# A change to a kernel

A Trainium2 kernel in Tile for eight cores. Each change is traced through the code before it is run; then its result is given, and at the end why.

## The inputs

From the reference program:

~~~python
kernel_name = 'mk_perceiver_d1_seqx_r2_d00bf1'
~~~

The reference program's inputs, by name, type and shape, before any split over the cores:

~~~text
x: bfloat16 [1, 512, 512]
ctx_1024: bfloat16 [1, 8192, 512]
L0_xattn_Wq: bfloat16 [512, 512]
L0_xattn_bq: bfloat16 [512]
L0_xattn_Wk: bfloat16 [512, 512]
L0_xattn_bk: bfloat16 [512]
L0_xattn_Wv: bfloat16 [512, 512]
L0_xattn_bv: bfloat16 [512]
L0_xattn_Wo: bfloat16 [512, 512]
L0_xattn_bo: bfloat16 [512]
L0_attn_W_Q: bfloat16 [512, 512]
L0_attn_W_K: bfloat16 [512, 512]
L0_attn_W_V: bfloat16 [512, 512]
L0_attn_W_O: bfloat16 [512, 512]
L0_attn_q_ln_w: bfloat16 [32]
L0_attn_q_ln_b: bfloat16 [32]
L0_attn_k_ln_w: bfloat16 [32]
L0_attn_k_ln_b: bfloat16 [32]
L0_attn_sparse_W_V: bfloat16 [16, 32, 128]
L0_attn_sparse_W_O: bfloat16 [16, 128, 32]
L0_ffn_Wg: bfloat16 [512, 8]
L0_ffn_W1: bfloat16 [8, 512, 1024]
L0_ffn_b1: bfloat16 [8, 1024]
L0_ffn_W2: bfloat16 [8, 1024, 512]
L0_ffn_b2: bfloat16 [8, 512]
~~~

## The kernel

This version passes the check below. Parts that the changes do not touch are left out, as marked.

~~~python
import concourse.bass as bass
import concourse.tile as tile
from concourse import mybir
from concourse.masks import make_identity
from concourse.kernels.custom_comms.mesh import tile_mesh_allgather_device, tile_mesh_alltoall_device
BF = mybir.dt.bfloat16
F32 = mybir.dt.float32
I32 = mybir.dt.int32
ACT = mybir.ActivationFunctionType
OP = mybir.AluOpType
AX = mybir.AxisListType
PSUM = bass.MemoryType.PSUM
GROUPS = [list(range(8))]
ALL = ("core_a", "core_b", "hbm")
def input_shard_spec():
    return {
        "L0_ffn_W1": (ALL, None, None),
        "L0_ffn_b1": (ALL, None),
        "L0_ffn_W2": (ALL, None, None),
    }
def kernel(tc, ins, outs):
    nc = tc.nc
# ... lines 23 to 26 left out
    V, S, T, G, SY = nc.vector, nc.scalar, nc.tensor, nc.gpsimd, nc.sync
    from contextlib import ExitStack
    with ExitStack() as st:
        cst = st.enter_context(tc.tile_pool(name="cst", bufs=1))
        wk = st.enter_context(tc.tile_pool(name="wk", bufs=2))
        w1p = st.enter_context(tc.tile_pool(name="w1p", bufs=1))
        pp = st.enter_context(tc.tile_pool(name="pp", bufs=4))
        ps_s = st.enter_context(tc.tile_pool(name="ps_s", bufs=3, space=PSUM))
        ps_o = st.enter_context(tc.tile_pool(name="ps_o", bufs=1, space=PSUM))
        ps_m = st.enter_context(tc.tile_pool(name="ps_m", bufs=1, space=PSUM))
        S.preload_act_table_set("natural_log_exp_and_others")
        def mm(o, l, r, start=True, stop=True, tp=None):
            T.matmul(o, lhsT=l, rhs=r, start=start, stop=stop, tile_position=tp)
        xs = cst.tile([128, 4, 512], BF, name="xs", tag="E")
        WkT = cst.tile([128, 4, 512], BF, name="WkT")
        WqT = cst.tile([128, 4, 512], BF, name="WqT")
        WvT = cst.tile([128, 4, 512], BF, name="WvT")
        WoT = cst.tile([128, 4, 512], BF, name="WoT")
        WOT = cst.tile([128, 4, 512], BF, name="WOT")
        ctxT = cst.tile([128, 4, 1024], BF, name="ctxT", tag="A")
        def wload(t, n, lo, hi):
            SY.dma_start_transpose(out=t[:, :, lo * 128:hi * 128], in_=ins[n][lo * 128:hi * 128, :])
        def cload(k):
            SY.dma_start_transpose(out=ctxT[:, :, k * 256:(k + 1) * 256],
                                   in_=ctx[0, bass.ds(pid * 1024 + k * 256, 256), :])
# ... lines 52 to 63 left out
        wT = cst.tile([128, 2, 4, 512], BF, name="wT")
        for i, n in enumerate(("L0_attn_W_Q", "L0_attn_W_K")):
            SY.dma_start_transpose(out=wT[:, i], in_=ins[n][:, :])
        idw = cst.tile([128, 512], BF, name="idw")
        V.memset(idw[:], 0.0)
        idb = cst.tile([128, 128], BF, name="idb")
        make_identity(nc, idb[:])
        eps = cst.tile([128, 1], F32, name="eps")
        G.memset(eps[:], 1e-5)
        tiny = cst.tile([64, 1], F32, name="tiny")
        G.memset(tiny[:], 1e-18)
        rowok = cst.tile([64, 1], BF, name="rowok")
# ... lines 76 to 78 left out
        def col4(name, dram, eng):
            t = cst.tile([128, 4], BF, name=name)
            eng.dma_start(out=t[:], in_=dram.rearrange("(c p) -> p c", p=128))
            f = cst.tile([128, 4], F32, name=name + "f")
            G.tensor_copy(f[:], t[:])
            return f
        bq = col4("bq", ins["L0_xattn_bq"], S)
        ones = cst.tile([128, 128], BF, name="ones")
        G.memset(ones[:], 1.0)
        bvf = col4("bv", ins["L0_xattn_bv"], G)
        blk = cst.tile([128, 128], BF, name="blk")
# ... lines 90 to 92 left out
        zero = cst.tile([128, 32], BF, name="zero")
        G.memset(zero[:], 0.0)
        def ln_stats(xin, n, name):
            st6 = wk.tile([n, 6], F32, name=name + "6")
            V.bn_stats(st6[:], xin)
            mv = wk.tile([n, 2], F32, name=name + "mv")
            V.bn_aggr(mv[:], st6[:])
            rs = wk.tile([n, 1], F32, name=name + "rs")
            S.activation(rs[:], mv[:, 1:2], ACT.Ln, bias=eps[:n])
            S.activation(rs[:], rs[:], ACT.Exp, scale=-0.5)
            return mv, rs
        xnT = cst.tile([128, 4, 512], BF, name="xnT", tag="F")
        qT = cst.tile([128, 4, 512], BF, name="qT", tag="C")
        kT = cst.tile([128, 4, 1024], BF, name="kT", tag="D")
        vN = cst.tile([128, 4, 8, 128], BF, name="vN", tag="B")
        snd = cst.tile([128, 4, 8, 128], BF, name="snd")
        rcv = cst.tile([128, 4, 8, 128], BF, name="rcv")
        rdall = cst.tile([128, 4, 64], F32, name="rdall")
        aT = cst.tile([128, 4, 64], BF, name="aT")
        SC = 32 ** -0.5
        def warm(n, rhs=None):
            p = ps_m.tile([128, 512], F32, name="pm")
            for _ in range(n):
                mm(p[:], idw[:, 0:128], idw[:] if rhs is None else rhs)
        def x_tiles():
            xn = [wk.tile([128, 512], BF, name=f"xn{i % 2}") for i in range(4)]
            warm(7)
            sts = {}
            def apply(i):
                mv, rs = sts[i]
                V.tensor_scalar(xn[i][:], xs[:, i, :], mv[:, 0:1], rs[:], OP.subtract, OP.mult)
                pt = ps_s.tile([128, 4, 128], BF, name="sp")
                for c in range(4):
                    T.transpose(pt[:, c, :], xn[i][:, c * 128:(c + 1) * 128], idb[:])
                if i < 2:
                    warm(1)
                return pt
            pts = {}
            sts[0] = ln_stats(xs[:, 0, :], 128, "lx0")
            sts[1] = ln_stats(xs[:, 1, :], 128, "lx1")
            pts[0] = apply(0)
            sts[2] = ln_stats(xs[:, 2, :], 128, "lx2")
            pts[1] = apply(1)
            S.copy(xnT[:, :, 0:128], pts[0][:])
            sts[3] = ln_stats(xs[:, 3, :], 128, "lx3")
            pts[2] = apply(2)
            S.copy(xnT[:, :, 128:256], pts[1][:])
            pts[3] = apply(3)
            V.tensor_copy(xnT[:, :, 256:384], pts[2][:])
            S.copy(xnT[:, :, 384:512], pts[3][:])
        def q_unit(g, pool=ps_m, nm="pm"):
            p = pool.tile([128, 512], F32, name=nm)
            for c in range(4):
                mm(p[:], WqT[:, c, g * 128:(g + 1) * 128], xnT[:, c, :], c == 0, c == 3)
            if g == 0:
                S.activation(qT[:, g, 0:256], p[:, 0:256], ACT.Identity, bias=bq[:, g:g + 1])
                V.tensor_scalar(qT[:, g, 256:512], p[:, 256:512], bq[:, g:g + 1], 0.0, OP.add, OP.bypass)
            else:
                V.tensor_scalar(qT[:, g, :], p[:], bq[:, g:g + 1], 0.0, OP.add, OP.bypass)
        def k_unit(g, hf, lo=0, hi=512, eng="V"):
            ks = slice(hf * 512 + lo, hf * 512 + hi)
            p = ps_m.tile([128, hi - lo], F32, name="pm")
            for c in range(4):
                mm(p[:], WkT[:, c, g * 128:(g + 1) * 128], ctxT[:, c, ks], c == 0, c == 3)
            if eng == "S":
                S.copy(kT[:, g, ks], p[:])
            else:
                V.tensor_copy(kT[:, g, ks], p[:])
        def v_unit(g, lo, hi):
            p = ps_m.tile([128, hi - lo, 128], F32, name="pm")
            for kt in range(lo, hi):
                for c in range(4):
                    mm(p[:, kt - lo, :], ctxT[:, c, kt * 128:(kt + 1) * 128], WvT[:, c, g * 128:(g + 1) * 128], c == 0, c == 3)
            V.tensor_copy(vN[:, g, lo:hi, :], p[:])
        def combine(g):
            p = ps_m.tile([128, 128], F32, name="pm")
            for r in range(8):
                mm(p[:], idb[:], rcv[:, g, r, :], r == 0, r == 7)
            V.reciprocal(rdall[:, g, :], p[:, 64:128])
            V.tensor_tensor(aT[:, g, :], p[:, 0:64], rdall[:, g, :], OP.mult)
        xo = cst.tile([64, 512], BF, name="xo")
        SY.dma_start(out=xo[:], in_=x[0, bass.ds(pid * 64, 64), :])
        bor = cst.tile([1, 512], BF, name="bor")
        SY.dma_start(out=bor[0:1, :], in_=ins["L0_xattn_bo"][:].rearrange("(o d) -> o d", o=1))
        wv = cst.tile([128, 4, 512], BF, name="wv")
        SY.dma_start(out=wv[:], in_=ins["L0_attn_W_V"].rearrange("(g p) d -> p g d", p=128))
        aff = cst.tile([128, 4], BF, name="aff")
# ... lines 180 to 182 left out
        afff = cst.tile([128, 4], F32, name="afff")
        G.tensor_scalar(afff[:, 0:2], aff[:, 0:2], SC, 0.0, OP.mult, OP.bypass)
        G.tensor_copy(afff[:, 2:4], aff[:, 2:4])
        swv = cst.tile([128, 16, 128], BF, name="swv")
        for h in range(4):
            SY.dma_start(out=swv[32 * h:32 * h + 32], in_=ins["L0_attn_sparse_W_V"].rearrange("h j k -> j h k"))
        swo = cst.tile([128, 16, 32], BF, name="swo")
        SY.dma_start(out=swo[:], in_=ins["L0_attn_sparse_W_O"].rearrange("h k d -> k h d"))
        wg = cst.tile([128, 4, 8], BF, name="wg")
        SY.dma_start(out=wg[:], in_=ins["L0_ffn_Wg"].rearrange("(c p) e -> p c e", p=128))
        w1 = cst.tile([128, 4, 1024], BF, name="w1")
        SY.dma_start(out=w1[:], in_=ins["L0_ffn_W1"][0].rearrange("(c p) h -> p c h", p=128))
        w2 = cst.tile([128, 8, 512], BF, name="w2")
        SY.dma_start(out=w2[:], in_=ins["L0_ffn_W2"][0].rearrange("(c p) h -> p c h", p=128))
        b1 = cst.tile([128, 8], BF, name="b1")
        SY.dma_start(out=b1[:], in_=ins["L0_ffn_b1"][0].rearrange("(c p) -> p c", p=128))
        b1f = cst.tile([128, 8], F32, name="b1f")
        G.tensor_copy(b1f[:], b1[:])
        b2 = cst.tile([8, 512], BF, name="b2")
        SY.dma_start(out=b2[:], in_=ins["L0_ffn_b2"][:, :])
        bvr = cst.tile([128, 4, 64], BF, name="bvr")
        for c in range(4):
            G.tensor_scalar(bvr[:, c, :], ones[:, 0:64], bvf[:, c:c + 1], 0.0, OP.mult, OP.bypass)
        U = cst.tile([128, 4, 256], BF, name="U")
        vwb = cst.tile([128, 4, 16], BF, name="vwb")
        owT = cst.tile([128, 32], BF, name="owT")
        Mt = cst.tile([64, 8, 512], BF, name="Mt", tag="B")
        G.memset(vwb[:], 0.0)
        G.memset(owT[:], 0.0)
        pool_work = []
        def halve(src, dst, w):
            pool_work.append(lambda w=w: G.tensor_tensor(dst[:, :, 0:w], src[:, :, 0:w], src[:, :, w:2 * w], OP.add))
            while w > 1:
                w //= 2
                pool_work.append(lambda w=w: G.tensor_tensor(dst[:, :, 0:w], dst[:, :, 0:w], dst[:, :, w:2 * w], OP.add))
        vh = w1p.tile([128, 16, 64], F32, name="below")
        halve(swv[:], vh, 64)
        def fold_v():
            for h in range(4):
                hs = slice(32 * h, 32 * h + 32)
                G.tensor_scalar(vwb[hs, h, :], vh[hs, :, 0], 1.0 / 128, 0.0, OP.mult, OP.bypass)
        pool_work.append(fold_v)
        for i in range(2):
            wh = wT[:, i].rearrange("p c (h d) -> p (c h) d", d=32)
            wm = w1p.tile([128, 64, 16], F32, name=f"wm{i}", tag=("z", "junk")[i])
# ... lines 228 to 233 left out
        def u_unit(c0):
            p = ps_m.tile([128, 2, 4, 64], F32, name="pm")
            for c in range(2):
                for g in range(4):
                    mm(p[:, c, g, :], wv[:, g, (c0 + c) * 128:(c0 + c + 1) * 128], vwb[:].rearrange("p b h -> p (b h)"))
            V.tensor_copy(U[:, c0:c0 + 2, :], p[:].rearrange("p c g h -> p c (g h)"))
        def ow_unit():
            p = ps_m.tile([128, 16], F32, name="pm")
            for j in range(4):
                for h in range(16):
                    mm(p[32 * j:32 * j + 32, h:h + 1], swo[:, h, :], ones[:, 0:1], tp=(0, 32 * j))
            V.tensor_scalar(owT[:, 0:16], p[:], 1.0 / 128, 0.0, OP.mult, OP.bypass)
        def m_unit(r0):
            p = ps_s.tile([64, 2, 512], F32, name="sp")
            for r in (r0, r0 + 1):
                for b in range(2):
                    c, j = divmod(2 * r + b, 4)
                    js = slice(32 * j, 32 * j + 32)
                    mm(p[32 * b:32 * b + 32, r - r0, :], owT[js, :], WOT[js, c, :], tp=(32 * j, 32 * b))
            S.copy(Mt[:, r0:r0 + 2, :], p[:])
        slots = {(0, 0): lambda: (k_unit(0, 0, 256, 512), v_unit(0, 0, 2)), (0, 1): lambda: k_unit(0, 1),
                 (0, 2): lambda: v_unit(0, 2, 4), (0, 3): lambda: q_unit(1), (0, 4): lambda: v_unit(0, 4, 8),
                 (0, 5): lambda: k_unit(1, 0), (0, 6): lambda: v_unit(1, 0, 4), (0, 7): lambda: k_unit(1, 1),
                 (1, 0): lambda: v_unit(1, 4, 8)}
        for g in range(1, 4):
            n = g + 1
            if g < 3:
                for i, u in enumerate((lambda n=n: q_unit(n), lambda n=n: k_unit(n, 0), lambda n=n: k_unit(n, 1),
                                       lambda n=n: v_unit(n, 0, 4), lambda n=n: v_unit(n, 4, 8))):
                    slots[g, 2 + i] = u
                slots[g, 7] = lambda g=g: combine(g - 1)
            else:
                for i, u in enumerate((lambda: u_unit(0), lambda: u_unit(2), lambda: combine(2))):
                    slots[g, 2 + i] = u
        slots[2, 0] = ow_unit
        sps, Ps, st8 = {}, {}, {}
        def scores(t):
            g, kt = divmod(t, 8)
            sps[t] = [ps_s.tile([128, 2, 512], F32, name="sp") for _ in range(2)]
            for j in range(4):
                r0 = 32 * j
                mm(sps[t][j // 2][:, j % 2, :], kT[r0:r0 + 32, g, kt * 128:(kt + 1) * 128], qT[r0:r0 + 32, g, :], tp=(r0, 0))
        def exps(t):
            Ps[t] = pp.tile([128, 4, 512], BF, name="P")
            for hp in range(2):
                S.activation(Ps[t][:, 2 * hp:2 * hp + 2, :], sps[t][hp][:], ACT.Exp, scale=SC)
        def dsum(src, first, last):
            for j in range(4):
                r0 = 32 * j
                mm(st8["pd"][r0:r0 + 32, :], ones[:, 0:32], src[:, j, :], first, last, tp=(0, r0))
        def values(t):
            g, kt = divmod(t, 8)
            if kt == 0:
                st8["po"] = ps_o.tile([128, 512], F32, name="po")
            for j in range(4):
                r0 = 32 * j
                mm(st8["po"][r0:r0 + 32, :], vN[:, g, kt, r0:r0 + 32], Ps[t][:, j, :], kt == 0, kt == 7, tp=(0, r0))
            if g == 3 and kt == 6:
                st8["pd"] = ps_m.tile([128, 512], F32, name="pm")
                dsum(st8["acc"], True, False)
                dsum(Ps[t], False, False)
            elif kt == 7:
                if g < 3:
                    st8["pd"] = ps_m.tile([128, 512], F32, name="pm")
                    dsum(Ps[t - 1], True, False)
                    dsum(st8["acc"], False, False)
                dsum(Ps[t], False, True)
                sv = st8["pd"][:].rearrange("p (s t) -> p s t", s=8)
                if g == 3:
                    S.copy(snd[:, g, :, 64:128], sv)
                else:
                    V.tensor_copy(snd[:, g, :, 64:128], sv)
                V.tensor_copy(snd[:, g, :, 0:64], st8["po"][:].rearrange("p (s t) -> p s t", s=8))
                tile_mesh_alltoall_device(tc, rcv[:, g], snd[:, g], replica_groups=GROUPS)
        def accumulate(t):
            kt = t % 8
            if kt == 1:
                st8["acc"] = w1p.tile([128, 4, 512], BF, name="acc")
                V.tensor_tensor(st8["acc"][:], Ps[t - 1][:], Ps[t][:], OP.add)
            elif 1 < kt < 6:
                V.tensor_tensor(st8["acc"][:], st8["acc"][:], Ps[t][:], OP.add)
        with tc.manual_schedule(engines={mybir.EngineType.PE, mybir.EngineType.Activation, mybir.EngineType.DVE}):
            x_tiles()
        PEQ = tc.manual_schedule(engines={mybir.EngineType.PE})
# ... lines 318 to 321 left out
        for t in range(32):
# ... lines 323 to 325 left out
            if 1 < t < 31:
                values(t - 2)
            if t == 30:
                values(29)
            if t == 31:
                values(30)
            u = slots.get(divmod(t, 8))
            if u:
                u()
# ... lines 335 to 342 left out
        xb = ps_o.tile([64, 512], F32, name="po")
# ... lines 344 to 349 left out
        combine(3)
        mm(xb[:], aT[:, 3, :], WoT[:, 3, :], False, True)
        warm(4)
        def carry(src, name):
            hi = cst.tile([64, 512], BF, name=name + "hi")
            S.copy(hi[:], src[:])
            lo = cst.tile([64, 512], BF, name=name + "lo")
            V.tensor_tensor(lo[:], src[:], hi[:], OP.subtract)
            return hi, lo
        def resume(hi, lo):
            nb = ps_o.tile([64, 512], F32, name="po")
            mm(nb[:], idb[:64, :64], hi[:], True, False)
            mm(nb[:], idb[:64, :64], lo[:], False, False)
            return nb
        def norm_T(src, name, mine):
            mv, rs = ln_stats(src[:], 64, name)
            xc = w1p.tile([64, 512], BF, name="xc")
            V.tensor_scalar(xc[:], src[:], mv[:, 0:1], rs[:], OP.subtract, OP.mult)
            pt = ps_m.tile([128, 4, 64], BF, name="pm")
            for c in range(4):
                T.transpose(pt[:, c, :], xc[:, c * 128:(c + 1) * 128], idb[:64, :64])
            V.tensor_copy(mine[:], pt[:])
        x1T = cst.tile([128, 4, 64], BF, name="x1T")
        qk = w1p.tile([128, 2, 4, 64], BF, name="qk")
        rstd = w1p.tile([128, 2, 256], F32, name="rstd")
        def head_norm(i):
            p2 = ps_s.tile([128, 2, 512], F32, name="sp")
            pq = p2[:, 0, 0:256]
            for g in range(4):
                for c in range(4):
                    mm(pq[:, g * 64:(g + 1) * 64], wT[:, i, c, g * 128:(g + 1) * 128], x1T[:, c, :], c == 0, c == 3)
            sq = wk.tile([128, 256], BF, name="sq")
            S.activation(sq[:], pq, ACT.Square)
            return pq, p2[:, 1, 0:256], sq
        def head_norm2(i, pq, pv, sq):
            mm(pv, blk[:], sq[:])
            S.activation(rstd[:, i], pv, ACT.Ln, bias=eps[:])
            S.activation(rstd[:, i], rstd[:, i], ACT.Exp, scale=-0.5)
            o = qk[:, i].rearrange("p g t -> p (g t)")
            V.scalar_tensor_tensor(o, pq, afff[:, 2 * i:2 * i + 1], rstd[:, i], OP.mult, OP.mult)
            if i == 0:
                V.tensor_scalar(o, o, afff[:, 1:2], 0.0, OP.add, OP.bypass)
        norm_T(xb, "l1", x1T)
        jr = w1p.tile([128, 256], BF, name="jr")
        ok2 = w1p.tile([128, 2], F32, name="ok2")
        rda = rdall[:].rearrange("p g t -> p (g t)")
        hk = head_norm(1)
        V.scalar_tensor_tensor(jr[:], rda, 1e-20, rda, OP.max, OP.is_equal, accum_out=ok2[:, 0:1])
        V.scalar_tensor_tensor(jr[:], rda, 1e20, rda, OP.min, OP.is_equal, accum_out=ok2[:, 1:2])
        okc = w1p.tile([128, 2], BF, name="okc")
        V.tensor_scalar(okc[:], ok2[:], 255.5, 0.0, OP.is_ge, OP.bypass)
        head_norm2(1, *hk)
        pf = ps_m.tile([1, 2], F32, name="pm")
        mm(pf[:], ones[:, 0:1], okc[:])
        fl2 = w1p.tile([1, 2], F32, name="fl2")
        V.tensor_copy(fl2[:], pf[:])
        flag1 = w1p.tile([1, 1], I32, name="flag1")
        V.tensor_scalar(flag1[:], fl2[:, 0:1], fl2[:, 1:2], 255.5, OP.add, OP.is_le)
        ENG1 = [mybir.EngineType.DVE, mybir.EngineType.Activation, mybir.EngineType.PE, mybir.EngineType.SP, mybir.EngineType.Pool]
        bad1 = nc.values_load(flag1[0:1, 0:1], engines=ENG1, min_val=0, max_val=1)
        with tc.If(bad1 > 0):
            qo = w1p.tile([128, 4, 64], BF, name="qo")
            SY.dma_start(out=qo[:], in_=qT[:, :, bass.ds(pid * 64, 64)])
            mo, mn, den, cr, rs16 = (w1p.tile([64, 16], F32, name=f"f{i}") for i in range(5))
            num = w1p.tile([64, 512], F32, name="z")
# ... lines 415 to 417 left out
            W = pp.tile([128, 4, 512], BF, name="P")
            sS = pp.tile([64, 8, 128], F32, name="P")
            Pb = pp.tile([64, 16, 128], BF, name="P")
            PT = pp.tile([128, 2048], BF, name="P")[:, 0:1024].rearrange("p (h q) -> p h q", h=16)
            cn, cT = W[:, 0], W[:, 1].rearrange("p (c k) -> p c k", c=4)
            kc, vc = W[:, 2].rearrange("p (c k) -> p c k", c=4), W[:, 3]
            with tc.For_i(0, 8192, 128) as k0:
                SY.dma_start(out=cn, in_=ctx[0, bass.ds(k0, 128), :])
                pt = ps_m.tile([128, 4, 128], BF, name="pm")
# ... lines 427 to 429 left out
                pk = ps_m.tile([128, 4, 128], F32, name="pm")
# ... lines 431 to 434 left out
                pv = ps_m.tile([128, 512], F32, name="pm")
# ... lines 436 to 438 left out
                ss = [ps_s.tile([64, 2, 4, 128], F32, name="sp") for _ in range(2)]
# ... lines 440 to 456 left out
                pt = ps_m.tile([128, 16, 64], BF, name="pm")
# ... lines 458 to 460 left out
                po = ps_s.tile([64, 16, 32], F32, name="sp")
# ... lines 462 to 468 left out
            ab = w1p.tile([64, 512], BF, name="xc")
            V.tensor_tensor(ab[:].rearrange("p (g j d) -> p j g d", g=4, j=4), num[:].rearrange("p (j g d) -> p j g d", j=4, g=4),
                            den[:].rearrange("p (j g) -> p j g", j=4).unsqueeze(3).broadcast_to([64, 4, 4, 32]), OP.mult)
            pt = ps_m.tile([128, 4, 64], BF, name="pm")
# ... lines 473 to 481 left out
            norm_T(xb, "l1", x1T)
            head_norm2(1, *head_norm(1))
        kE = cst.tile([128, 4, 8, 64], BF, name="kE", tag="E")
        tile_mesh_allgather_device(tc, kE[:], qk[:, 1], "R p g t -> S p g R t", replica_groups=GROUPS)
        p = ps_m.tile([64, 256], F32, name="pm")
        for c in range(4):
            mm(p[:], x1T[:, c, :], U[:, c, :], c == 0, c == 3)
        vm = cst.tile([64, 256], BF, name="vm")
        V.tensor_copy(vm[:], p[:])
        vE = cst.tile([128, 4, 272], BF, name="vE")
        G.memset(vE[:, :, 256:272], 0.0)
        tile_mesh_allgather_device(tc, vE[:, :, 0:256], vm[:], "R (a t) f -> S (R a) t f", {"t": 4, "a": 16}, replica_groups=GROUPS)
        head_norm2(0, *head_norm(0))
        x1c = carry(xb, "x1")
        warm(4)
        zt_ = ps_s.tile([64, 512], F32, name="sp")
        dt_ = ps_m.tile([64, 512], F32, name="pm")
        zn, dn = zt_[:], dt_[:]
# ... lines 500 to 502 left out
        P2 = [pp.tile([128, 2, 16, 64], BF, name="P") for _ in range(2)]
        def ptile(tp):
            for hp in range(2):
                sp = ps_s.tile([128, 2, 512], F32, name="sp")
                for t2 in range(2):
                    for g in range(4):
                        for j2 in range(2):
                            j = 2 * hp + j2
                            js = slice(32 * j, 32 * j + 32)
                            o = t2 * 256 + g * 64
                            mm(sp[:, j2, o:o + 64], kE[js, g].rearrange("p r t -> p (r t)")[:, 2 * tp + t2::4], qk[js, 0, g, :], tp=(32 * j, 0))
                Pv = P2[tp][:].rearrange("p t (g j) q -> p j (t g) q", j=4)[:, 2 * hp:2 * hp + 2]
                S.activation(Pv, sp[:].rearrange("p j (x q) -> p j x q", q=64), ACT.Exp)
        def ztile(t):
            P = P2[t // 2][:, t % 2]
            for h in range(16):
                for b in range(2):
                    bs = slice(32 * b, 32 * b + 32)
                    mm(zn[bs, 32 * h:32 * h + 32], vE[:, t, 16 * h:16 * h + 32], P[:, h, bs], False, t == 3 and h == 15, tp=(0, 32 * b))
        def dtile(t):
            for b in range(2):
                bs = slice(32 * b, 32 * b + 32)
                mm(dn[bs], ones[:, 0:32], P2[t // 2][:, t % 2, :, bs], t == 0, t == 3, tp=(0, 32 * b))
# ... lines 526 to 530 left out
        rd = w1p.tile([64, 512], F32, name="rd2")
        S.activation(rd[:], dn, ACT.Ln)
        S.activation(rd[:], rd[:], ACT.Exp, scale=-1.0)
        okd2 = w1p.tile([64, 2], F32, name="okd2")
        jr2 = w1p.tile([64, 512], BF, name="junk2")
        dsb = w1p.tile([64, 512], F32, name="below")
        V.tensor_copy(dsb[:], dn)
        V.scalar_tensor_tensor(jr2[:], dsb[:], 1e-15, dsb[:], OP.max, OP.is_equal, accum_out=okd2[:, 0:1])
        V.scalar_tensor_tensor(jr2[:], dsb[:], 1e15, dsb[:], OP.min, OP.is_equal, accum_out=okd2[:, 1:2])
        okd = w1p.tile([64, 1], F32, name="okd")
        V.tensor_tensor(okd[:], okd2[:, 0:1], okd2[:, 1:2], OP.add)
        ok = w1p.tile([64, 2], BF, name="ok")
        V.tensor_scalar(ok[:, 0:1], okd[:], 1023.5, 0.0, OP.is_ge, OP.bypass)
        z = w1p.tile([64, 512], F32, name="z")
        V.tensor_tensor(z[:], zn, rd[:], OP.mult)
        _c = [0]
        def col(n=1):
            _c[0] += 1
            return w1p.tile([64, n], F32, name=f"c{_c[0]}")
        NW = 24
        iot, mv, sd, tA, nB, cA, sB, u, r, f, t2, tN, D = (col(*a) for a in ((NW + 1,), (2,), (), (2,), (2,), (2,), (2,), (), (), (), (), (), (2,)))
        G.iota(iot[:], [[1, NW + 1]], 0, 0, allow_small_or_imprecise_dtypes=True)
        junk = w1p.tile([64, 512], F32, name="junk")
        junk2 = w1p.tile([64, 512], BF, name="junk2")
# ... lines 555 to 559 left out
        TGT = 116.0
        def pair(i, lo, width, mean, floor, dst):
            V.scalar_tensor_tensor(tA[:, i:i + 1], sd[:], lo, mean, OP.mult, OP.add)
            V.scalar_tensor_tensor(nB[:, i:i + 1], sd[:], -width, tA[:, i:i + 1], OP.mult, OP.subtract)
            S.activation(junk2[:], z[:], ACT.Sign, bias=nB[:, i:i + 1], accum_out=sB[:, i:i + 1])
            V.tensor_scalar(junk[:], z[:], tA[:, i:i + 1], 0.0, OP.is_ge, OP.add, accum_out=cA[:, i:i + 1])
            V.tensor_scalar(D[:, i:i + 1], sd[:], width, 0.0, OP.mult, OP.bypass)
            V.scalar_tensor_tensor(u[:], sB[:, i:i + 1], -0.5, cA[:, i:i + 1], OP.mult, OP.add)
            V.tensor_scalar(u[:], u[:], 256.0, floor, OP.subtract, OP.max)
            V.reciprocal(r[:], u[:])
            V.scalar_tensor_tensor(f[:], cA[:, i:i + 1], TGT, r[:], OP.subtract, OP.mult)
            V.scalar_tensor_tensor(dst, f[:], D[:, i:i + 1], tA[:, i:i + 1], OP.mult, OP.add)
        pair(0, 0.5, 0.38, mv[:, 0:1], 10.0, t2[:])
        pair(1, -0.05, 0.1, t2[:], 13.0, tN[:])
        for r0 in range(0, 8, 2):
            m_unit(r0)
        cnt = col()
        V.tensor_scalar(junk[:], z[:], tN[:], 0.0, OP.is_ge, OP.add, accum_out=cnt[:])
        below = w1p.tile([64, 512], F32, name="below")
        V.scalar_tensor_tensor(below[:], junk[:], -3e38, z[:], OP.mult, OP.add)
        srt = col(NW + 1)
        V.max(srt[:, 1:9], below[:])
        pos, hot, thr, dev, miss = col(), col(NW + 1), col(), col(), col()
        V.tensor_scalar(pos[:], cnt[:], -1.0, 128.0, OP.mult, OP.add)
        V.tensor_scalar(dev[:], pos[:], -0.5 * NW, 0.0, OP.add, OP.bypass)
        V.tensor_tensor(dev[:], dev[:], dev[:], OP.mult)
        V.tensor_scalar(ok[:, 1:2], dev[:], 0.25 * NW * NW + 0.5, 0.0, OP.is_le, OP.bypass)
        pf2 = ps_m.tile([1, 2], F32, name="pm")
        mm(pf2[:, 0:1], ok[:, 0:1], ones[0:64, 0:1])
        mm(pf2[:, 1:2], ok[:, 1:2], rowok[:])
        V.match_replace(junk[:], srt[:, 1:9], below[:], -3e38)
        V.max(srt[:, 9:17], junk[:])
        fl = w1p.tile([1, 2], F32, name="fl")
        V.tensor_copy(fl[:], pf2[:])
        flag = w1p.tile([1, 2], I32, name="flag")
        V.tensor_scalar(flag[:, 0:1], fl[:, 0:1], 63.5, 0.0, OP.is_le, OP.bypass)
        V.tensor_scalar(flag[:, 1:2], fl[:, 0:1], fl[:, 1:2], 95.5, OP.add, OP.is_le)
        V.tensor_copy(srt[:, 0:1], tN[:])
        V.match_replace(below[:], srt[:, 9:17], junk[:], -3e38)
        V.max(srt[:, 17:25], below[:])
        V.scalar_tensor_tensor(hot[:], iot[:], pos[:], srt[:], OP.is_equal, OP.mult, accum_out=thr[:])
        zrow = cst.tile([64, 8, 64], BF, name="zrow")
# ... lines 602 to 607 left out
        with tc.If(bad2 > 0):
            with tc.If(badd > 0):
                zt = ps_s.tile([64, 512], F32, name="sp")
                with tc.For_i(0, 4, 1) as g:
                    qg = wk.tile([128, 64], BF, name="qg")
                    V.tensor_copy(qg[:], qk[:, 0].rearrange("p g t -> p (g t)")[:, bass.ds(g * 64, 64)])
                    kg = wk.tile([128, 512], BF, name="xn0")
                    V.tensor_copy(kg[:], kE[:].rearrange("p g r t -> p (g r t)")[:, bass.ds(g * 512, 512)])
                    vg = wk.tile([128, 4, 80], BF, name="vg")
                    V.tensor_copy(vg[:], vE[:, :, bass.ds(g * 64, 80)])
                    for j in range(4):
                        js = slice(32 * j, 32 * j + 32)
                        sp = ps_s.tile([64, 512], F32, name="sp")
                        mm(sp[:], qg[js, :], kg[js, :], tp=(32 * j, 0))
                        nm, dh = wk.tile([64, 1], F32, name="nm"), wk.tile([64, 1], F32, name="dh")
                        V.tensor_reduce(nm[:], sp[:], AX.X, OP.max)
                        V.tensor_scalar(nm[:], nm[:], -1.0, 0.0, OP.mult, OP.bypass)
                        Pf = pp.tile([64, 512], F32, name="P")
                        S.activation(Pf[:], sp[:], ACT.Exp, bias=nm[:], accum_out=dh[:])
                        V.reciprocal(dh[:], dh[:])
                        Pn = pp.tile([64, 512], BF, name="P")
                        V.tensor_scalar(Pn[:], Pf[:], dh[:], 0.0, OP.mult, OP.bypass)
                        pt = ps_m.tile([128, 4, 64], BF, name="pm")
                        for t in range(4):
                            T.transpose(pt[:, t, :], Pn[:, t::4], idb[:64, :64])
                        PT = wk.tile([128, 4, 64], BF, name="PT")
# ... lines 634 to 646 left out
        zall = cst.tile([64, 8, 64], BF, name="zall")
        tile_mesh_alltoall_device(tc, zall[:], zrow[:], replica_groups=GROUPS)
        xb = resume(*x1c)
        warm(6)
        for rr in range(8):
            mm(xb[:], zall[:, rr, :], Mt[:, rr, :], False, rr == 7)
        warm(5)
        x2m = cst.tile([128, 4, 64], BF, name="x2m")
        norm_T(xb, "l2", x2m)
        x2e = cst.tile([128, 4, 8, 64], BF, name="x2e", tag="F")
        tile_mesh_allgather_device(tc, x2e[:], x2m[:], "R p c t -> S p c R t", replica_groups=GROUPS)
        p = ps_m.tile([64, 8], F32, name="pm")
        for c in range(4):
            mm(p[:], x2m[:, c, :], wg[:, c, :], c == 0, c == 3)
        x2c = carry(xb, "x2")
        lg = wk.tile([64, 8], F32, name="lg")
        V.tensor_copy(lg[:], p[:])
        warm(6)
        m8 = wk.tile([64, 8], F32, name="m8")
        V.max(m8[:], lg[:])
        nm1 = wk.tile([64, 1], F32, name="nm1")
        V.tensor_scalar(nm1[:], m8[:, 0:1], -1.0, 0.0, OP.mult, OP.bypass)
        gt = wk.tile([64, 8], F32, name="gt")
        S.activation(gt[:], lg[:], ACT.Exp, bias=nm1[:])
        mk = wk.tile([64, 8], F32, name="mk")
        V.tensor_scalar(mk[:], lg[:], m8[:, 1:2], 0.0, OP.is_ge, OP.bypass)
        V.tensor_tensor(gt[:], gt[:], mk[:], OP.mult)
        gs = wk.tile([64, 1], F32, name="gs")
        V.tensor_reduce(gs[:], gt[:], AX.X, OP.add)
        V.reciprocal(gs[:], gs[:])
        gw = wk.tile([64, 8], BF, name="gw")
        V.tensor_scalar(gw[:], gt[:], gs[:], 0.0, OP.mult, OP.bypass)
        gsel = w1p.tile([64, 4, 8, 16], BF, name="gsel")
# ... lines 680 to 682 left out
        gS = cst.tile([128, 4, 64], BF, name="gS")
        gT = cst.tile([8, 64], BF, name="gT")
        def gate_T():
            pt = ps_m.tile([128, 5, 64], BF, name="pm")
            for i in range(4):
                T.transpose(pt[:, i, :], gsel[:, i].rearrange("t e a -> t (e a)"), idb[:64, :64])
            T.transpose(pt[0:8, 4, :], gw[:], idb[:64, :64])
            V.tensor_copy(gS[:], pt[:, 0:4, :])
            V.tensor_copy(gT[:], pt[0:8, 4, :])
        hT = cst.tile([128, 8, 4, 8, 16], BF, name="hT", tag="B")
        for m in range(8):
            p = ps_s.tile([128, 512], F32, name="sp")[:]
# ... lines 695 to 702 left out
            if m == 3:
                gate_T()
            if m == 6:
                xb = resume(*x2c)
                mm(xb[:], gT[:], b2[:], False, False)
        ys = cst.tile([128, 4, 512], BF, name="ys", tag="C")
        yr = cst.tile([128, 4, 512], BF, name="yr", tag="D")
        for i in range(4):
            p = ps_s.tile([128, 512], F32, name="sp")[:]
# ... lines 712 to 724 left out
        for i in range(4):
            mm(xb[:], gS[:, i, :], yr[:, i, :], False, i == 3)
        PEQ.__exit__(None, None, None)
        fo = cst.tile([64, 512], BF, name="fo")
        V.tensor_copy(fo[:, 0:256], xb[:, 0:256])
        S.copy(fo[:, 256:512], xb[:, 256:512])
        fa = cst.tile([64, 8, 512], BF, name="fa", tag="A")
# ... lines 732 to 734 left out
~~~

## The check

Each version is built for the chip and then run in the instruction-level simulator with its race detector on. The run must end, and the outputs must be finite and agree with the reference within bounds. A version can fail by a data race, a semaphore race, a deadlock, NaN or inf, wrong values, a read of memory that it has not written, or a refusal by the build. The simulator fills memory that was never written with NaN and refuses most reads of bytes that still belong to an earlier tile. Tile gives a tile its slot at its first write; tiles of one tag take their slots in the order in which the code first writes them, while other ready work may be reordered; a deadlock over slots is found when the kernel is built.

## Change 1, to the kernel above

~~~diff
--- before.py
+++ after.py
@@ -108,10 +108,11 @@
         snd = cst.tile([128, 4, 8, 128], BF, name="snd")
         rcv = cst.tile([128, 4, 8, 128], BF, name="rcv")
         rdall = cst.tile([128, 4, 64], F32, name="rdall")
+        ok2 = cst.tile([128, 4], F32, name="ok2")
         aT = cst.tile([128, 4, 64], BF, name="aT")
         SC = 32 ** -0.5
-        def warm(n, rhs=None):
-            p = ps_m.tile([128, 512], F32, name="pm")
+        def warm(n, rhs=None, pool=None):
+            p = (pool or ps_m).tile([128, 512], F32, name="sp" if pool else "pm")
             for _ in range(n):
                 mm(p[:], idw[:, 0:128], idw[:] if rhs is None else rhs)
         def x_tiles():
@@ -124,7 +125,7 @@
                 pt = ps_s.tile([128, 4, 128], BF, name="sp")
                 for c in range(4):
                     T.transpose(pt[:, c, :], xn[i][:, c * 128:(c + 1) * 128], idb[:])
-                if i < 2:
+                if i != 2:
                     warm(1)
                 return pt
             pts = {}
@@ -170,6 +171,12 @@
                 mm(p[:], idb[:], rcv[:, g, r, :], r == 0, r == 7)
             V.reciprocal(rdall[:, g, :], p[:, 64:128])
             V.tensor_tensor(aT[:, g, :], p[:, 0:64], rdall[:, g, :], OP.mult)
+            for lo, src in ((0, rdall[:, 0:3]), (2, rdall[:, 3:4])):
+                if g == 2 + lo // 2:
+                    src = src.rearrange("p g t -> p (g t)")
+                    jr = wk.tile([128, 192], BF, name="jr")[:, 0:src.shape[1]]
+                    V.scalar_tensor_tensor(jr, src, 1e-20, src, OP.max, OP.is_equal, accum_out=ok2[:, lo:lo + 1])
+                    V.scalar_tensor_tensor(jr, src, 1e20, src, OP.min, OP.is_equal, accum_out=ok2[:, lo + 1:lo + 2])
         xo = cst.tile([64, 512], BF, name="xo")
         SY.dma_start(out=xo[:], in_=x[0, bass.ds(pid * 64, 64), :])
         bor = cst.tile([1, 512], BF, name="bor")
@@ -255,17 +262,14 @@
                  (0, 2): lambda: v_unit(0, 2, 4), (0, 3): lambda: q_unit(1), (0, 4): lambda: v_unit(0, 4, 8),
                  (0, 5): lambda: k_unit(1, 0), (0, 6): lambda: v_unit(1, 0, 4), (0, 7): lambda: k_unit(1, 1),
                  (1, 0): lambda: v_unit(1, 4, 8)}
-        for g in range(1, 4):
+        for g in range(1, 3):
             n = g + 1
-            if g < 3:
-                for i, u in enumerate((lambda n=n: q_unit(n), lambda n=n: k_unit(n, 0), lambda n=n: k_unit(n, 1),
-                                       lambda n=n: v_unit(n, 0, 4), lambda n=n: v_unit(n, 4, 8))):
-                    slots[g, 2 + i] = u
-                slots[g, 7] = lambda g=g: combine(g - 1)
-            else:
-                for i, u in enumerate((lambda: u_unit(0), lambda: u_unit(2), lambda: combine(2))):
-                    slots[g, 2 + i] = u
-        slots[2, 0] = ow_unit
+            for i, u in enumerate((lambda n=n: q_unit(n), lambda n=n: k_unit(n, 0), lambda n=n: k_unit(n, 1),
+                                   lambda n=n: v_unit(n, 0, 4), lambda n=n: v_unit(n, 4, 8))):
+                slots[divmod(8 * g + 4 + i, 8)] = u
+        slots[2, 1] = ow_unit
+        for i, u in enumerate((lambda: combine(0), lambda: u_unit(0), lambda: u_unit(2), lambda: combine(1), lambda: combine(2))):
+            slots[3, 2 + i] = u
         sps, Ps, st8 = {}, {}, {}
         def scores(t):
             g, kt = divmod(t, 8)
@@ -277,10 +281,6 @@
             Ps[t] = pp.tile([128, 4, 512], BF, name="P")
             for hp in range(2):
                 S.activation(Ps[t][:, 2 * hp:2 * hp + 2, :], sps[t][hp][:], ACT.Exp, scale=SC)
-        def dsum(src, first, last):
-            for j in range(4):
-                r0 = 32 * j
-                mm(st8["pd"][r0:r0 + 32, :], ones[:, 0:32], src[:, j, :], first, last, tp=(0, r0))
         def values(t):
             g, kt = divmod(t, 8)
             if kt == 0:
@@ -288,29 +288,25 @@
             for j in range(4):
                 r0 = 32 * j
                 mm(st8["po"][r0:r0 + 32, :], vN[:, g, kt, r0:r0 + 32], Ps[t][:, j, :], kt == 0, kt == 7, tp=(0, r0))
-            if g == 3 and kt == 6:
-                st8["pd"] = ps_m.tile([128, 512], F32, name="pm")
-                dsum(st8["acc"], True, False)
-                dsum(Ps[t], False, False)
-            elif kt == 7:
-                if g < 3:
-                    st8["pd"] = ps_m.tile([128, 512], F32, name="pm")
-                    dsum(Ps[t - 1], True, False)
-                    dsum(st8["acc"], False, False)
-                dsum(Ps[t], False, True)
-                sv = st8["pd"][:].rearrange("p (s t) -> p s t", s=8)
-                if g == 3:
-                    S.copy(snd[:, g, :, 64:128], sv)
-                else:
-                    V.tensor_copy(snd[:, g, :, 64:128], sv)
-                V.tensor_copy(snd[:, g, :, 0:64], st8["po"][:].rearrange("p (s t) -> p s t", s=8))
-                tile_mesh_alltoall_device(tc, rcv[:, g], snd[:, g], replica_groups=GROUPS)
+            if g == 3 and kt == 7:
+                denominators(t, True)
+        def denominators(t, late=False):
+            g = t // 8
+            pd = ps_m.tile([128, 512], F32, name="pm")
+            for i, src in enumerate((st8["acc"], Ps[t])):
+                for j in range(4):
+                    mm(pd[32 * j:32 * j + 32, :], ones[:, 0:32], src[:, j, :], i == 0, i == 1, tp=(0, 32 * j))
+            pov = st8["po"][:].rearrange("p (s t) -> p s t", s=8)
+            sv = pd[:].rearrange("p (s t) -> p s t", s=8)
+            V.tensor_copy(snd[:, g, :, 0:64], pov)
+            (S.copy if late else V.tensor_copy)(snd[:, g, :, 64:128], sv)
+            tile_mesh_alltoall_device(tc, rcv[:, g], snd[:, g], replica_groups=GROUPS)
         def accumulate(t):
             kt = t % 8
             if kt == 1:
                 st8["acc"] = w1p.tile([128, 4, 512], BF, name="acc")
                 V.tensor_tensor(st8["acc"][:], Ps[t - 1][:], Ps[t][:], OP.add)
-            elif 1 < kt < 6:
+            elif 1 < kt < 7:
                 V.tensor_tensor(st8["acc"][:], st8["acc"][:], Ps[t][:], OP.add)
         with tc.manual_schedule(engines={mybir.EngineType.PE, mybir.EngineType.Activation, mybir.EngineType.DVE}):
             x_tiles()
@@ -323,12 +319,12 @@
             exps(t)
             if t < 31:
                 scores(t + 1)
+            if t % 8 == 2 and t > 2:
+                denominators(t - 3)
             if 1 < t < 31:
                 values(t - 2)
-            if t == 30:
-                values(29)
-            if t == 31:
-                values(30)
+            if t > 29:
+                values(t - 1)
             u = slots.get(divmod(t, 8))
             if u:
                 u()
@@ -349,7 +345,7 @@
             mm(xb[:], aT[:, g, :], WoT[:, g, :], False, False)
         combine(3)
         mm(xb[:], aT[:, 3, :], WoT[:, 3, :], False, True)
-        warm(4)
+        warm(5, pool=ps_s)
         def carry(src, name):
             hi = cst.tile([64, 512], BF, name=name + "hi")
             S.copy(hi[:], src[:])
@@ -372,12 +368,14 @@
         x1T = cst.tile([128, 4, 64], BF, name="x1T")
         qk = w1p.tile([128, 2, 4, 64], BF, name="qk")
         rstd = w1p.tile([128, 2, 256], F32, name="rstd")
+        def project(i, pq):
+            for g in range(4):
+                for c in range(4):
+                    mm(pq[:, g * 64:(g + 1) * 64], wT[:, i, c, g * 128:(g + 1) * 128], x1T[:, c, :], c == 0, c == 3)
         def head_norm(i):
             p2 = ps_s.tile([128, 2, 512], F32, name="sp")
             pq = p2[:, 0, 0:256]
-            for g in range(4):
-                for c in range(4):
-                    mm(pq[:, g * 64:(g + 1) * 64], wT[:, i, c, g * 128:(g + 1) * 128], x1T[:, c, :], c == 0, c == 3)
+            project(i, pq)
             sq = wk.tile([128, 256], BF, name="sq")
             S.activation(sq[:], pq, ACT.Square)
             return pq, p2[:, 1, 0:256], sq
@@ -390,21 +388,22 @@
             if i == 0:
                 V.tensor_scalar(o, o, afff[:, 1:2], 0.0, OP.add, OP.bypass)
         norm_T(xb, "l1", x1T)
-        jr = w1p.tile([128, 256], BF, name="jr")
-        ok2 = w1p.tile([128, 2], F32, name="ok2")
-        rda = rdall[:].rearrange("p g t -> p (g t)")
         hk = head_norm(1)
-        V.scalar_tensor_tensor(jr[:], rda, 1e-20, rda, OP.max, OP.is_equal, accum_out=ok2[:, 0:1])
-        V.scalar_tensor_tensor(jr[:], rda, 1e20, rda, OP.min, OP.is_equal, accum_out=ok2[:, 1:2])
-        okc = w1p.tile([128, 2], BF, name="okc")
-        V.tensor_scalar(okc[:], ok2[:], 255.5, 0.0, OP.is_ge, OP.bypass)
+        hq = head_norm(0)
+        oks = w1p.tile([128, 1], F32, name="oks")
+        okc = w1p.tile([128, 1], BF, name="okc")
+        V.tensor_reduce(oks[:], ok2[:], AX.X, OP.add)
+        V.tensor_scalar(okc[:], oks[:], 511.5, 0.0, OP.is_ge, OP.bypass)
+        pf = ps_m.tile([1, 1], F32, name="pm")
+        mm(pf[:], okc[:], ones[:, 0:1])
         head_norm2(1, *hk)
-        pf = ps_m.tile([1, 2], F32, name="pm")
-        mm(pf[:], ones[:, 0:1], okc[:])
-        fl2 = w1p.tile([1, 2], F32, name="fl2")
-        V.tensor_copy(fl2[:], pf[:])
+        pvm = ps_m.tile([64, 256], F32, name="pm")
+        for c in range(4):
+            mm(pvm[:], x1T[:, c, :], U[:, c, :], c == 0, c == 3)
+        vm = cst.tile([64, 256], BF, name="vm")
+        S.copy(vm[:], pvm[:])
         flag1 = w1p.tile([1, 1], I32, name="flag1")
-        V.tensor_scalar(flag1[:], fl2[:, 0:1], fl2[:, 1:2], 255.5, OP.add, OP.is_le)
+        V.tensor_scalar(flag1[:], pf[:], 127.5, 0.0, OP.is_le, OP.bypass)
         ENG1 = [mybir.EngineType.DVE, mybir.EngineType.Activation, mybir.EngineType.PE, mybir.EngineType.SP, mybir.EngineType.Pool]
         bad1 = nc.values_load(flag1[0:1, 0:1], engines=ENG1, min_val=0, max_val=1)
         with tc.If(bad1 > 0):
@@ -458,7 +457,7 @@
                 for h in range(16):
                     T.transpose(pt[:, h, :], Pb[:, h, :], idb[:64, :64])
                 V.tensor_copy(PT, pt[:])
-                po = ps_s.tile([64, 16, 32], F32, name="sp")
+                po = ps_m.tile([64, 16, 32], F32, name="pm")
                 for j in range(4):
                     for g in range(4):
                         mm(po[:, 4 * j + g, :], PT[:, 4 * j + g, :], vc[:, (4 * g + j) * 32:(4 * g + j + 1) * 32])
@@ -481,19 +480,20 @@
                 mm(xb[:], aT[:, g, :], WoT[:, g, :], False, g == 3)
             norm_T(xb, "l1", x1T)
             head_norm2(1, *head_norm(1))
+            project(0, hq[0])
+            S.activation(hq[2][:], hq[0], ACT.Square)
+            pvm = ps_m.tile([64, 256], F32, name="pm")
+            for c in range(4):
+                mm(pvm[:], x1T[:, c, :], U[:, c, :], c == 0, c == 3)
+            V.tensor_copy(vm[:], pvm[:])
         kE = cst.tile([128, 4, 8, 64], BF, name="kE", tag="E")
         tile_mesh_allgather_device(tc, kE[:], qk[:, 1], "R p g t -> S p g R t", replica_groups=GROUPS)
-        p = ps_m.tile([64, 256], F32, name="pm")
-        for c in range(4):
-            mm(p[:], x1T[:, c, :], U[:, c, :], c == 0, c == 3)
-        vm = cst.tile([64, 256], BF, name="vm")
-        V.tensor_copy(vm[:], p[:])
+        head_norm2(0, *hq)
         vE = cst.tile([128, 4, 272], BF, name="vE")
         G.memset(vE[:, :, 256:272], 0.0)
         tile_mesh_allgather_device(tc, vE[:, :, 0:256], vm[:], "R (a t) f -> S (R a) t f", {"t": 4, "a": 16}, replica_groups=GROUPS)
-        head_norm2(0, *head_norm(0))
         x1c = carry(xb, "x1")
-        warm(4)
+        warm(4, pool=ps_s)
         zt_ = ps_s.tile([64, 512], F32, name="sp")
         dt_ = ps_m.tile([64, 512], F32, name="pm")
         zn, dn = zt_[:], dt_[:]
@@ -529,18 +529,15 @@
                   lambda: ztile(2), lambda: ztile(3)):
             f()
         rd = w1p.tile([64, 512], F32, name="rd2")
-        S.activation(rd[:], dn, ACT.Ln)
-        S.activation(rd[:], rd[:], ACT.Exp, scale=-1.0)
-        okd2 = w1p.tile([64, 2], F32, name="okd2")
-        jr2 = w1p.tile([64, 512], BF, name="junk2")
-        dsb = w1p.tile([64, 512], F32, name="below")
-        V.tensor_copy(dsb[:], dn)
-        V.scalar_tensor_tensor(jr2[:], dsb[:], 1e-15, dsb[:], OP.max, OP.is_equal, accum_out=okd2[:, 0:1])
-        V.scalar_tensor_tensor(jr2[:], dsb[:], 1e15, dsb[:], OP.min, OP.is_equal, accum_out=okd2[:, 1:2])
-        okd = w1p.tile([64, 1], F32, name="okd")
-        V.tensor_tensor(okd[:], okd2[:, 0:1], okd2[:, 1:2], OP.add)
-        ok = w1p.tile([64, 2], BF, name="ok")
-        V.tensor_scalar(ok[:, 0:1], okd[:], 1023.5, 0.0, OP.is_ge, OP.bypass)
+        dsb = w1p.tile([64, 512], F32, name="dsb")
+        with tc.manual_schedule(engines={mybir.EngineType.PE, mybir.EngineType.Activation}):
+            S.activation(rd[:], dn, ACT.Ln)
+            S.activation(rd[:], rd[:], ACT.Exp, scale=-1.0)
+            S.copy(dsb[:], dn)
+        dcl = w1p.tile([64, 512], F32, name="dcl")
+        G.tensor_scalar(dcl[:], dsb[:], 1e-15, 1e15, OP.max, OP.min)
+        deq = w1p.tile([64, 512], BF, name="deq")
+        G.tensor_tensor(deq[:], dcl[:], dsb[:], OP.subtract)
         z = w1p.tile([64, 512], F32, name="z")
         V.tensor_tensor(z[:], zn, rd[:], OP.mult)
         _c = [0]
@@ -571,8 +568,13 @@
             V.scalar_tensor_tensor(dst, f[:], D[:, i:i + 1], tA[:, i:i + 1], OP.mult, OP.add)
         pair(0, 0.5, 0.38, mv[:, 0:1], 10.0, t2[:])
         pair(1, -0.05, 0.1, t2[:], 13.0, tN[:])
+        hold = cst.tile([128, 512], BF, name="hold")
+        G.memset(hold[:], 0.0)
+        V.tensor_copy(hold[0:64, 0:1], tN[:])
+        warm(1, hold[:])
         for r0 in range(0, 8, 2):
             m_unit(r0)
+        warm(6)
         cnt = col()
         V.tensor_scalar(junk[:], z[:], tN[:], 0.0, OP.is_ge, OP.add, accum_out=cnt[:])
         below = w1p.tile([64, 512], F32, name="below")
@@ -583,17 +585,24 @@
         V.tensor_scalar(pos[:], cnt[:], -1.0, 128.0, OP.mult, OP.add)
         V.tensor_scalar(dev[:], pos[:], -0.5 * NW, 0.0, OP.add, OP.bypass)
         V.tensor_tensor(dev[:], dev[:], dev[:], OP.mult)
-        V.tensor_scalar(ok[:, 1:2], dev[:], 0.25 * NW * NW + 0.5, 0.0, OP.is_le, OP.bypass)
+        pe_ = ps_m.tile([128, 1], F32, name="pm")
+        for c in range(4):
+            mm(pe_[:], deq[:, c * 128:(c + 1) * 128], ones[0:64, 0:1], c == 0, c == 3)
+        okx = w1p.tile([128, 1], BF, name="okx")
+        V.tensor_scalar(okx[:], pe_[:], 0.0, 0.0, OP.is_equal, OP.bypass)
+        ok = w1p.tile([64, 1], BF, name="ok")
+        V.tensor_scalar(ok[:], dev[:], 0.25 * NW * NW + 0.5, 0.0, OP.is_le, OP.bypass)
         pf2 = ps_m.tile([1, 2], F32, name="pm")
-        mm(pf2[:, 0:1], ok[:, 0:1], ones[0:64, 0:1])
-        mm(pf2[:, 1:2], ok[:, 1:2], rowok[:])
+        mm(pf2[:, 0:1], okx[:], ones[:, 0:1])
+        mm(pf2[:, 1:2], ok[:], rowok[:])
+        warm(6)
         V.match_replace(junk[:], srt[:, 1:9], below[:], -3e38)
         V.max(srt[:, 9:17], junk[:])
         fl = w1p.tile([1, 2], F32, name="fl")
         V.tensor_copy(fl[:], pf2[:])
         flag = w1p.tile([1, 2], I32, name="flag")
-        V.tensor_scalar(flag[:, 0:1], fl[:, 0:1], 63.5, 0.0, OP.is_le, OP.bypass)
-        V.tensor_scalar(flag[:, 1:2], fl[:, 0:1], fl[:, 1:2], 95.5, OP.add, OP.is_le)
+        V.tensor_scalar(flag[:, 0:1], fl[:, 0:1], 127.5, 0.0, OP.is_le, OP.bypass)
+        V.tensor_scalar(flag[:, 1:2], fl[:, 0:1], fl[:, 1:2], 159.5, OP.add, OP.is_le)
         V.tensor_copy(srt[:, 0:1], tN[:])
         V.match_replace(below[:], srt[:, 9:17], junk[:], -3e38)
         V.max(srt[:, 17:25], below[:])
@@ -647,10 +656,9 @@
         zall = cst.tile([64, 8, 64], BF, name="zall")
         tile_mesh_alltoall_device(tc, zall[:], zrow[:], replica_groups=GROUPS)
         xb = resume(*x1c)
-        warm(6)
         for rr in range(8):
             mm(xb[:], zall[:, rr, :], Mt[:, rr, :], False, rr == 7)
-        warm(5)
+        warm(4, pool=ps_s)
         x2m = cst.tile([128, 4, 64], BF, name="x2m")
         norm_T(xb, "l2", x2m)
         x2e = cst.tile([128, 4, 8, 64], BF, name="x2e", tag="F")
@@ -661,7 +669,7 @@
         x2c = carry(xb, "x2")
         lg = wk.tile([64, 8], F32, name="lg")
         V.tensor_copy(lg[:], p[:])
-        warm(6)
+        warm(6, pool=ps_s)
         m8 = wk.tile([64, 8], F32, name="m8")
         V.max(m8[:], lg[:])
         nm1 = wk.tile([64, 1], F32, name="nm1")
@@ -700,11 +708,6 @@
                 V.tensor_scalar(ho, p, b1f[:, m:m + 1], 0.0, OP.add, OP.max)
             else:
                 S.activation(ho, p, ACT.Relu, bias=b1f[:, m:m + 1])
-            if m == 3:
-                gate_T()
-            if m == 6:
-                xb = resume(*x2c)
-                mm(xb[:], gT[:], b2[:], False, False)
         ys = cst.tile([128, 4, 512], BF, name="ys", tag="C")
         yr = cst.tile([128, 4, 512], BF, name="yr", tag="D")
         for i in range(4):
@@ -722,6 +725,9 @@
                 lo = 0 if i == 2 else 3
                 tile_mesh_alltoall_device(tc, yr[:, lo:i + 1].rearrange("p i d -> p (i d)"), ys[:, lo:i + 1].rearrange("p i d -> p (i d)"),
                                           "R (S a) f -> S (R a) f", replica_groups=GROUPS)
+        gate_T()
+        xb = resume(*x2c)
+        mm(xb[:], gT[:], b2[:], False, False)
         for i in range(4):
             mm(xb[:], gS[:, i, :], yr[:, i, :], False, i == 3)
         PEQ.__exit__(None, None, None)
~~~

### Trace

1. Hunks in order.
 - `ok2` becomes a `cst` [128, 4] F32 tile. `warm` gains a pool choice (`ps_s` tag "sp" or `ps_m` tag "pm").
 - `apply` also warms for i = 3.
 - `combine` writes `ok2` through a `wk` tile "jr".
 - The slot table moves units: g = 1 and 2 shift two steps later, `ow_unit` goes to (2,1), and the combines go to (3,2), (3,5), (3,6).
 - `dsum` is replaced by `denominators`, run at t = 10, 18, 26 and in `values(31)`. `acc` now takes kt = 6.
 - `hq` is computed before the If. `pf`, `pvm`, `vm` and `flag1` are reordered, and the If gets `po` in `ps_m` plus recomputation.
 - The denominator check moves to ACT, Pool and PE (`dsb`, `dcl`, `deq`, `pe_`), with `okx` on DVE.
 - `hold` is added and several warms are moved or added.
 - `gate_T` and the second `resume` move after the last all-to-all.

2. PSUM capacity: "sp" is [128, 2, 512] F32 = 4 KiB, two banks, times 3 = six banks. `ps_o` and `ps_m` take one each, so all 8 banks are in use, as before. The Trainium skill's PSUM page gives 8 banks of 2 KiB per partition. The new tiles fit: `po` [64, 16, 32] F32 is 2048 B and a warm tile in "sp" is 2048 B.

3. Slot table. g = 1 puts q, k, k, v, v of group 2 at t = 12, 13, 14, 15, 16. `scores(16)` is issued at t = 15, after q and both k units. `values(16)` runs at t = 18 and `values(20)` at t = 22, both after `v_unit(2, 4, 8)` at t = 16. Group 3 gets t = 20 to 24, with `scores(24)` at t = 23 and `values(28)` at t = 30. (1,0) keeps `v_unit(1, 4, 8)`, and (2,1) is free for `ow_unit`. Every unit precedes its reader.

4. Does delaying the denominators lose `po` or `Ps`? At t = 10, `denominators(t - 3)` handles tile 7. It comes before `values(8)`, which is what rebinds `st8["po"]`, so the group 0 `po` is still bound. `values(7)` ran at t = 9, so its sum is complete. `pp` has 4 slots: `Ps[7]` is reused by `Ps[11]`, written at t = 11, after this reader in code. t = 26 handles 23 the same way. On PE, `values(8)` waits for the V copy of `po`, and that copy needs only earlier matmuls, so no cycle forms.

5. Does `st8["acc"]` still name group 0 at t = 10? The call of `accumulate` lies in the left-out lines 335 to 342, after `u()`; the diff context shows that 323 to 325 hold only exps and scores. In the passing code `values(30)` at t = 31 reads `acc` with kt = 5 included, so tile 29 was accumulated by t = 30: the lag is 0 or 1. With lag 1, `accumulate(9)` runs at the end of t = 10, after `denominators(7)`, and `accumulate(30)` runs at t = 31, before a `values(31)` placed after it. With lag 0, `acc` would be rebound at t = 9 and the denominators would be wrong. The deciding line is left out and no printed line refutes the working lag, so this stays open as a risk.

6. Denominator count: `acc` holds kt 0 to 6 because `elif 1 < kt < 7`, and `Ps[t]` adds kt 7. That is eight tiles. Start is on i = 0 and stop on i = 1, per 32-partition quadrant. The skill's PSUM page says a start clears only the quadrants written, so the four column strips do not disturb each other.

7. `ok2`: g = 2 writes columns 0 and 1 over `rdall[:, 0:3]`, 192 values, after combine(0) at t = 26 and combine(1) at t = 29. g = 3 writes columns 2 and 3 over 64 values. A clean row sums to 2·192 + 2·64 = 512, against 511.5. `pf` is [128,1] against [128,1], giving 128 against 127.5. All four columns are written before `V.tensor_reduce`.

8. `ps_m` has one slot. `pvm` follows `pf`, but the last reader of `pf`, `flag1`, is written after the copy of `pvm`. A cycle? `flag1` needs only `pf`. DVE is not under PEQ's engine set, and the V work ahead of it in `head_norm2(1)` needs the `blk` matmul, which PE issues before `pvm`. `pf` is therefore released without `pvm`. Likewise `warm(6)` after `pf2` waits for the `fl` copy, which needs no later PE work.

9. `ps_s` inside the If: `hq` holds one slot and `ss` takes two, total 3. The former third user `po` now says `ps_m.tile([64, 16, 32], F32, name="pm")`, after `V.tensor_copy(PT, pt[:])` has freed that slot. `head_norm(1)` there takes one slot. "sq" has two buffers: the If's third comes after the `hk` one was consumed by its `blk` matmul, and `hq[2]` keeps its own. `project(0, hq[0])` and the Square rewrite both from the repaired `x1T`, and `vm` is rewritten too. The `pv` half is first written in `head_norm2(0, *hq)`.

10. Denominator check: `dsb` is copied by ACT out of PSUM, so Pool reads only SBUF, satisfying the skill's ban on GPSIMD touching PSUM. In-range values give `deq` = 0. `pe_` has lhsT [64,128] and rhs [64,1], giving [128,1], written whole before `okx` reads it. `okx` sums to 128 against 127.5. The combined test was 64 + x against 95.5; it is now 128 + x against 159.5, the same demand x > 31.5. Nested `manual_schedule` names PE and Activation, and the three ACT ops follow `dn` in code order; how the builder nests it is not printed.

11. `hold`: memset whole, then [0:64, 0:1] written from `tN`; the warm reads all 128 rows, all of them written. PE waits there for `tN`, whose chain uses V and S and no later PE output. `dn`'s "pm" slot is free after the `dsb` copy, and `m_unit` uses "sp", with `zt_` released by the `z` product.

12. Tail: `gate_T` uses "pm" after `lg` was read. `resume(*x2c)` takes the `ps_o` slot after `norm_T` and `carry` read the old `xb`. hi starts the group, and `yr` i = 3 stops it. `gS` and `gT` are written before their printed readers.

13. Space: `dsb`, `dcl`, `deq` and `hold` add about 6 KiB. The printed tiles come to roughly 185 KiB against the 208 KiB usable, so there is no tight margin.

14. Weighing: no printed line yields a certain fault. The riskiest new access is the late read of `st8["acc"]` at t = 10, 18, 26. It is safe if the unseen `accumulate` call lags by one, as the passing code allows; otherwise wrong values would result. The single-slot `ps_m` chain is closed by `flag1` depending on `pf` alone. The forecast is a pass.

Verdict before the run: it passes the check (chance of passing: 68 in 100).

### Result

The version passed the check.

## Why change 1 passed

A near version deadlocked:

~~~text
concourse.bass_interp.DeadlockException: Deadlock detected!
Tile sp_1401 (needed by I-1358, BassTileLoopBlock from kernel.py::423) is waiting for a slot of tag 'sp' (without tag= or offset=, a tile's tag is its name) of pool 'ps_s' (bufs=3); only 1 of that tag's slots is held (by sp_1290), but this control-flow block can't start until as many are free as its body uses.
If the tiles on a line above must be live at the same time, raise bufs= for their tag or give some of them another tag.
Core 0, ins I-1469, InstReciprocal from kernel.py::467 deadlocked waiting for instruction I-1431, InstTensorTensor from kernel.py::455 to complete in instruction I-1469
[cut]
~~~

From that version to this one (the hunks that bear on the fault; 4 others are left out):

~~~diff
--- before.py
+++ after.py
@@ -458,5 +458,5 @@
                     T.transpose(pt[:, h, :], Pb[:, h, :], idb[:64, :64])
                 V.tensor_copy(PT, pt[:])
-                po = ps_s.tile([64, 16, 32], F32, name="sp")
+                po = ps_m.tile([64, 16, 32], F32, name="pm")
                 for j in range(4):
                     for g in range(4):
~~~

The riskiest place is the PSUM slot budget of the `For_i` loop inside `tc.If(bad1 > 0)`. The change computes `hq = head_norm(0)` before the If and reads it after, in `head_norm2(0, *hq)`, so one of the three "sp" slots stays held across the loop. The loop body also takes `ss`, two "sp" tiles.

The near version still had `po = ps_s.tile([64, 16, 32], F32, name="sp")`. Its message, for the loop block, says that one slot (`sp_1290`) is held and that the block "can't start until as many are free as its body uses". Only two were free, while `ss` and `po` together needed three. Of the printed "sp" tiles written before the loop, only that of `hq` is used after it, so `sp_1290` is that tile. The rule comes from the message.

The line that closes it is `po = ps_m.tile([64, 16, 32], F32, name="pm")`. The body then needs two "sp" slots, one plus two is three, and "pm" passes in turn from `pt`, after `V.tensor_copy(PT, pt[:])`, to `po`. Before the change no `hq` was held there; the `hk` tile's last printed reader is `head_norm2(1, *hk)`, before the If.

The four other differing hunks are left out as not bearing on the fault.

On a chip. No chip run of this version is shown, and a pass in the simulator leaves that open.

The trace in hindsight. The forecast was right. Step 9 decided it: "`hq` holds one slot and `ss` takes two, total 3", closed by the `po` line in `ps_m`. It did not state that a loop block waits for all its slots before it starts.

Step 8 holds: `V.tensor_scalar(flag1[:], pf[:], 127.5, 0.0, OP.is_le, OP.bypass)` reads `pf` alone, and the copy of `pvm` written before it, `S.copy(vm[:], pvm[:])`, is on ACT, so it does not hold `flag1` back on DVE.

Step 5 rested on left-out lines; the pass settles that `acc` is still the old group's at t = 10. Step 10 left the nesting of `manual_schedule` open; the build accepted it. Step 13's "roughly 185 KiB" counts the printed tiles only; the build found space for all of them.

To carry over. When a change keeps a tile live across a Tile loop block whose body does not use it, count the slots of that tag held by such tiles plus all that the body uses against `bufs`: here the block could not start until as many were free as its body uses.
